# A change to a kernel

A Trainium2 kernel in raw Bass. Each change is traced through the code before it is run; then its result is given, and at the end why.

## The inputs

From the reference program:

~~~python
kernel_name = 'mk_flamingo_gated_d4_seqx_r8_b4f111'
~~~

The reference program's inputs, by name, type and shape:

~~~text
x: float32 [16, 128, 128]
ctx_1024: float32 [16, 128, 128]
mask_BxS2_bk0: bool [16, 128]
mask_Bx1xSxS2_ik1: int32 [16, 1, 128, 128]
mask_Bx1x1xS2_ik0: int32 [16, 1, 1, 128]
g_xattn: float32 [4]
g_ffn: float32 [4]
L0_xattn_ln_x_g: float32 [128]
L0_xattn_ln_x_b: float32 [128]
L0_xattn_ln_l_g: float32 [128]
L0_xattn_ln_l_b: float32 [128]
L0_xattn_q_gamma: float32 [64]
L0_xattn_k_gamma: float32 [64]
L0_xattn_W_q: float32 [128, 128]
L0_xattn_W_kv: float32 [128, 256]
L0_xattn_W_out: float32 [128, 128]
L0_xattn_b_out: float32 [128]
L0_ffn_gate_weight: float32 [16, 128]
L0_ffn_expert_up: float32 [16, 128, 64]
L0_ffn_expert_down: float32 [16, 64, 128]
L0_ffn_shared_up: float32 [128, 256]
L0_ffn_shared_down: float32 [256, 128]
L1_xattn_Wq: float32 [128, 1024]
L1_xattn_Wk: float32 [128, 1024]
L1_xattn_Wv: float32 [128, 1024]
L1_xattn_Wo: float32 [1024, 128]
L1_xattn_bo: float32 [128]
L1_ffn_W_fc: float32 [512, 128]
L1_ffn_b_fc: float32 [512]
L1_ffn_A_fc: float32 [16, 128]
L1_ffn_B_fc: float32 [512, 16]
L1_ffn_W_proj: float32 [128, 512]
L1_ffn_b_proj: float32 [128]
L1_ffn_A_proj: float32 [16, 512]
L1_ffn_B_proj: float32 [128, 16]
L2_xattn_Wq: float32 [128, 128]
L2_xattn_bq: float32 [128]
L2_xattn_Wk: float32 [128, 128]
L2_xattn_bk: float32 [128]
L2_xattn_Wv: float32 [128, 128]
L2_xattn_bv: float32 [128]
L2_xattn_Wo: float32 [128, 128]
L2_xattn_bo: float32 [128]
L2_ffn_gate_w: float32 [8, 128]
L2_ffn_expert_w: float32 [8, 128, 128]
L2_ffn_expert_b: float32 [8, 128]
L2_ffn_combine_w: float32 [128, 128]
L3_xattn_wq: float32 [128, 128]
L3_xattn_bq: float32 [128]
L3_xattn_wk: float32 [128, 128]
L3_xattn_bk: float32 [128]
L3_xattn_wv: float32 [128, 128]
L3_xattn_bv: float32 [128]
L3_xattn_wo: float32 [128, 128]
L3_xattn_bo: float32 [128]
L3_ffn_gate_weight: float32 [32, 128]
L3_ffn_e_score_correction_bias: float32 [32]
L3_ffn_experts_gate_up: float32 [32, 128, 128]
L3_ffn_experts_down: float32 [32, 128, 64]
L3_ffn_shared_gate_w: float32 [128, 128]
L3_ffn_shared_up_w: float32 [128, 128]
L3_ffn_shared_down_w: float32 [128, 128]
~~~

## The kernel

This version passes the check below. Parts that the changes do not touch are left out, as marked.

~~~python
import concourse.bass as bass
from concourse import mybir
from contextlib import ExitStack
F32 = mybir.dt.float32
BF16 = mybir.dt.bfloat16
I32 = mybir.dt.int32
U8 = mybir.dt.uint8
ALU = mybir.AluOpType
ACT = mybir.ActivationFunctionType
AX = mybir.AxisListType
P = 128
NB = 16
T = NB * P
GB = 4
NG = NB // GB
GT = GB * P
LN_EPS = 1e-5
MASKED = -float(2.0 ** 100)
ROUND = 12582912.0
COLS = ["ln_x_g", "ln_x_b", "ln_l_g", "ln_l_b", "q_gamma", "k_gamma", "b_out0", "bo1", "b_proj",
        "bq2", "bk2", "bq3", "bk3"]
COL = {n: i for i, n in enumerate(COLS)}
C_BFC = len(COLS)
# ... lines 24 to 31 stand in the diff
        for j in range(per):
            step(i, j)
    with eng.Fori(first, n_outer) as i:
        for j in range(per):
            step(i, j)
    for j in range(longest_lag):
        step(n_outer, j)
def back(i, j, lag, per, n_outer):
    j -= lag
    while j < 0:
        i, j = i - 1, j + per
    if isinstance(i, int) and not 0 <= i < n_outer:
        return None
    return i, j
def wait_count(eng, sem, n):
    if isinstance(n, int) and n <= 0:
        return
    eng.wait_ge(sem, n)
class Kernel:
    def __init__(self, nc, ctx, dram, out):
        self.nc, self.ctx, self.dram, self.out = nc, ctx, dram, out
        self.psum = ctx.enter_context(nc.psum_tensor("psum", [P, 8, 512], F32))
        self.bank = [self.psum[:, i, :] for i in range(8)]
        sb = self.sb
        self.x = sb("x", [P, T])
        self.xnt = sb("xnt", [P, T])
        self.ctx_tok = sb("ctx_tok", [P, T])
        self.ctxt = sb("ctxt", [P, T])
        self.big = [sb(f"big{i}", [P, T]) for i in range(3)]
        self.negb = sb("negb", [P, T])
        self.mask16 = self.negb[:, 0:T // 2].bitcast(BF16)
        self.ident = sb("ident", [P, P])
        self.headmask8 = sb("headmask8", [P, 16])
        self.headmask64 = sb("headmask64", [P, 2])
# ... lines 66 to 72 stand in the diff
        self.mask3p = sb("mask3p", [96, 2, P], BF16)
        self.cols = sb("cols", [P, NCOL])
        self.rows = sb("rows", [P, NROW])
        self.gate = sb("gate", [P, 8])
        self.gbias = sb("gbias", [P, 8])
        self.mv = sb("mv", [P, NB * 2])
        self.bn = sb("bn", [P, 2 * 6])
        self.x_new = sb("x_new", [P, 2, P])
        self.mv_new = sb("mv_new", [P, 2, 2])
        self.rstd = sb("rstd", [P, 5 * NB])
        self.mask0 = sb("mask0", [P, T], U8)
        self.mask2 = sb("mask2", [P, T], I32)
        self.w = {}
        self.sels = sb("sels", [P, 2048], BF16)
        self.combt = sb("combt", [P, T], BF16)
# ... lines 88 to 94 stand in the diff
        one = self.nc.alloc_semaphore(name)
        self.own.append(one)
        return one
    def stage(self, make, *args, **named):
        self.own = []
        make(self, *args, **named)
        for one in self.own:
            self.nc.gpsimd.sem_clear(one)
        for one in self.cleared:
            self.nc.release_semaphore(one)
        self.cleared = self.own
    def set_full_mask(self, dve, stepped, done):
        dve.tensor_scalar(self.mask16, self.mask2[:, :], 0.0, MASKED, ALU.is_equal, ALU.mult).then_inc(done, 1)
    def full_mask_rows(self, b):
        return self.ident16[:, :], self.mask16[:, b * P:(b + 1) * P]
    def set_key_mask(self, dve, stepped, done):
# ... lines 111 to 122 left out
        dve.sem_inc(done, 1)
    def key_mask_rows(self, b):
        return self.pick[:, b, :], self.mask3p[:, 0, :]
    def col(self, name):
        return self.cols[:, COL[name]:COL[name] + 1]
class Arena:
    def __init__(self, k):
        self.k, self.at = k, 0
    def take(self, words, pattern=None, **sizes):
        a = self.k.work[:, self.at:self.at + words]
        self.at += words
        assert self.at <= 13 * 1024, self.at
        return a.rearrange(pattern, **sizes) if pattern else a
# ... lines 136 to 159 left out
def load_and_constants(k):
# ... lines 161 to 174 left out
    with nc.Block() as block:
        @block.sync
        def _(sp):
            for dst, name in early_loads:
                src = d[name]
                sp.dma_start(dst[:, :], src).then_inc(early, 16)
            sp.dma_start(k.mask0[:, :], d["mask0"].broadcast_to([P, T])).then_inc(k.late[0], 16)
            sp.dma_start(k.ctxt[:, :], d["ctxt"]).then_inc(ctxt_loaded, 16)
# ... lines 183 to 185 left out
        def _(pool):
            pool.memset(k.ident[:, :], 0.0).then_inc(made, 1)
# ... lines 188 to 207 left out
            for part in range(3):
                pool.wait_ge(ones, 8 + part)
                pool.affine_select(out=k.pick[:, :, :], in_=k.pick[:, :, :], compare_op=ALU.not_equal,
                                   fill=1.0, base=-32 * part, pattern=[[-1, NB], [0, P]],
                                   channel_multiplier=1).then_inc(ones, 1)
            pool.wait_ge(made, 8)
            pool.tensor_copy(k.ident16[:, :], k.ident[:, :]).then_inc(ones, 1)
        @block.scalar
        def _(act):
            act.wait_ge(early, 64)
            act.activation(k.gate[:, :], k.rows[:, R_G:R_G + 8], ACT.Tanh).then_inc(tanh_done, 1)
        @block.vector
        def _(dve):
            dve.memset(k.gbias[:, :], 0.0).then_inc(conv, 1)
            dve.wait_ge(tanh_done, 1)
            dve.wait_ge(conv, 1)
            for s, name in k.tail_bias.items():
                dve.tensor_tensor(k.gbias[:, s:s + 1], k.gate[:, s:s + 1], k.col(name), ALU.mult)\
                   .then_inc(conv, 1)
            dve.wait_ge(early, 64)
# ... lines 228 to 234 stand in the diff
            dve.tensor_reduce(k.headmask4[:, :], k.headmask8[:, :].rearrange("p (g i) -> p i g", g=4), AX.X,
                              ALU.add).then_inc(conv, 1)
def load_into_free(k, block, pairs):
    @block.sync
    def _(sp):
        sp.wait_ge(k.late[2], k.late_count[2])
        for dst, src in pairs:
            sp.dma_start(dst[:, :], src).then_inc(k.late[3], 16)
            k.late_count[3] += 16
def normalise(k, tag, src, dst, dst_t=None, gain=None, bias=None, stats=False, twice=False, loads=()):
# ... lines 245 to 247 left out
    mv = k.mv[:, :].rearrange("p (b two) -> p b two", two=2)
    var, std, r, t, r2 = (k.rstd[:, n * NB:(n + 1) * NB] for n in range(5))
    with nc.Block() as block:
# ... lines 251 to 253 left out
        def _(dve):
            done = [0]
            def link(ins):
                done[0] += 1
                ins.then_inc(chain, 1)
                dve.wait_ge(chain, done[0])
            if stats:
                bn = k.work[:, 12 * 1024:12 * 1024 + 6 * NB].rearrange("p (b c) -> p b c", b=NB)
# ... lines 262 to 290 left out
        def _(act):
# ... lines 292 to 296 left out
            if dst_t is not None:
                for g in range(NG):
                    act.wait_ge(turned, g + 1)
                    act.activation(dst_t[:, g * GT:(g + 1) * GT], k.bank[g][:, :], ACT.Identity,
                                   scale=gain if gain is not None else 1.0,
                                   bias=bias if bias is not None else 0.0).then_inc(copied, 1)
# ... lines 303 to 311 left out
def residual(k, dve, sub, b, psum, added, stated, slot, n):
    xb = k.x[:, bass.ds(b * P, P)]
    if sub == 7:
        dve.tensor_tensor(xb, psum, xb, ALU.add).then_inc(added, 1)
        return
    new, bn, mean_var = k.x_new[:, slot, :], k.bn[:, 6 * slot:6 * slot + 6], k.mv_new[:, slot, :]
    dve.tensor_tensor(new, psum, xb, ALU.add).then_inc(added, 1)
    dve.wait_ge(added, n + 1)
    dve.bn_stats(bn, new).then_inc(stated, 1)
    dve.wait_ge(stated, 2 * n + 1)
    dve.tensor_scalar(xb, new, 1.0, None, ALU.mult)
    dve.bn_aggr(mean_var, bn).then_inc(stated, 1)
    dve.wait_ge(stated, 2 * n + 2)
    dve.tensor_scalar(k.mv[:, bass.ds(b * 2, 2)], mean_var, 1.0, None, ALU.mult)
def l0_queries_keys_values(k, lat_t, ctxn_t, qn, kl, kc, v):
    nc, bank = k.nc, k.bank
    a = Arena(k)
    sq = a.take(2 * 3 * P, "p (n c) -> p n c", n=2)
    total, root, inv = (a.take(12, "p (n h) -> p n h", n=2) for _ in range(3))
    normed = a.take(2 * 3 * P, "p (n c) -> p n c", n=2)
    S = {n: k.sem("l0p_" + n) for n in
         ("proj", "sq", "total", "root", "guard", "inv", "scaled", "turn", "copied")}
    wq, wkv = k.w["wq0"], k.w["wkv0"]
    def heads(x):
        return x.rearrange("p (h c) -> p h c", c=64)
    with nc.Block() as block:
# ... lines 338 to 341 left out
        def _(pe):
            pe.wait_ge(k.late[0], k.late_count[0])
            for n in range(NB + 2):
                if n < NB:
                    own, other, s = bank[n % 2], bank[2 + n % 2], slice(n * P, (n + 1) * P)
# ... lines 347 to 416 left out
    nc, bank, sub = k.nc, k.bank, 0
    a = Arena(k)
    qm = a.take(2 * 256, "p (n h c) -> p n h c", n=2, h=2)
    prob = a.take(2 * 512, "p (n c) -> p n c", n=2)
    probt = a.take(2 * 512, "p (n c) -> p n c", n=2)
    nmax = a.take(4, "p (n h) -> p n h", n=2)
    rsum = a.take(4, "p (n h) -> p n h", n=2)
    rinv = a.take(4, "p (n h) -> p n h", n=2)
    on = a.take(P)
    ot = a.take(P)
    yt = a.take(P)
    S = {n: k.sem("l0a_" + n) for n in
         ("qm", "score", "mask", "max", "exp", "turn", "pt", "pv", "inv", "on", "tail1", "ot",
          "proj", "yt", "tail2", "added", "stated")}
    per = 2
    def num(i, j):
        return i * per + j
    tail = Tail(k, S, sub, num, on, ot, yt, k.w["wo0"], 6)
# ... lines 435 to 528 left out
        self.k, self.S, self.sub, self.num = k, S, sub, num
        self.on, self.ot, self.yt, self.wo = on, ot, yt, wo
        self.turned, self.proj, self.back = k.bank[5], k.bank[proj_bank], k.bank[7]
# ... lines 532 to 570 left out
def small_head_attention(k, tag, sub, names, bias_q, bias_k, bv, bo, mask_rows, set_mask, weights_of):
    nc, bank, psum = k.nc, k.bank, k.psum
    a = Arena(k)
    qt = a.take(2 * GT, "p (n c) -> p n c", n=2)
    kt = a.take(2 * GT, "p (n c) -> p n c", n=2)
# ... lines 576 to 578 left out
    prob = a.take(2 * T, "p (n c) -> p n c", n=2)
    probt = a.take(4 * 512, "p (n c) -> p n c", n=4)
    nmax = a.take(2 * 16, "p (n h) -> p n h", n=2)
    rinv = a.take(P)
    ot = a.take(2 * P, "p (n c) -> p n c", n=2)
    bn = a.take(6)
    wq, wk, wv, wo = (k.w[n] for n in names)
    scale = 8.0 ** -0.5
    S = {n: k.sem(f"{tag}_" + n) for n in
         ("setup", "stepped", "zero", "proj", "k", "q", "v", "km", "vp", "score", "max", "sub", "exp", "turn", "pt", "pv",
          "inv", "on", "out", "added", "stated", "xb")}
# ... lines 590 to 597 left out
    with nc.Block() as block:
# ... lines 599 to 601 left out
            def project(g, which, out):
                s = slice(g * GT, (g + 1) * GT)
                if which == 0:
                    mm = pe.matmul(out[:, :], wk[:, :], k.ctxt[:, s], start=True, stop=True)
                elif which == 1:
                    mm = pe.matmul(out[:, :], wq[:, :], k.xnt[:, s], start=True, stop=True)
                else:
                    for b in range(GB):
                        mm = pe.matmul(out[:, b * P:(b + 1) * P],
                                       k.ctxt[:, (g * GB + b) * P:(g * GB + b + 1) * P], wv[:, :],
                                       start=True, stop=True)
                mm.then_inc(S["proj"], 1)
            def score(b):
                c, q = b % 2, qt[:, (b // GB) % 2, (b % GB) * P:(b % GB + 1) * P]
                for half in range(2):
                    if b:
                        pe.wait_ge(S["sub"], 2 * b - 1 + half)
                    for g in (2 * half, 2 * half + 1):
                        lhs, rhs = mask_rows(b)
                        pe.matmul(bank[g][:, :].rearrange("p (i c) -> p i c", i=4), lhs,
                                  rhs.unsqueeze(1).broadcast_to([rhs.shape[0], 4, P]),
                                  start=True, stop=False)
                pe.wait_ge(S["q"], b // GB + 1)
                pe.wait_ge(S["km"], b + 1)
                for g in range(4):
                    r = slice(32 * g, 32 * g + 32)
                    mm = pe.matmul(bank[g][:, :], q[r, :], km[r, c, :, :].rearrange("p i c -> p (i c)"),
                                   start=False, stop=True)
                mm.then_inc(S["score"], 1)
            def turn(b, g):
                n = 4 * b + g
                if g % 2 == 0:
                    pe.wait_ge(S["exp"], 2 * b + g // 2 + 1)
                if n >= 2:
                    pe.wait_ge(S["pt"], n - 1)
                for i in range(4):
                    h = 4 * g + i
                    mm = pe.transpose(bank[4 + g % 2][:, i * P:(i + 1) * P],
                                      prob[:, b % 2, h * P:(h + 1) * P], k.ident[:, :])
                mm.then_inc(S["turn"], 1)
            def gather(b):
                pe.wait_ge(S["vp"], b + 1)
                if b:
                    pe.wait_ge(S["on"], b)
                for g in range(4):
                    pe.wait_ge(S["pt"], 4 * b + g + 1)
                    for i in range(4):
                        r, h = slice(32 * i, 32 * i + 32), 4 * g + i
                        pe.matmul(bank[6][r, 0:P], vp[:, b % 2, h * 32:(h + 1) * 32],
                                  probt[:, g, i * P:(i + 1) * P],
                                  start=(g == 0), stop=False, skip_group_check=True)
                    for i in range(4):
                        r = slice(32 * i, 32 * i + 32)
                        mm = pe.matmul(bank[6][r, P:2 * P], k.ones8[:, g, :],
                                       probt[:, g, i * P:(i + 1) * P],
                                       start=False, stop=(g == 3), skip_group_check=True)
                mm.then_inc(S["pv"], 1)
# ... lines 659 to 691 left out
        def _(pool):
            xv = k.x[:, :].rearrange("p (b c) -> p b c", b=NB)
            pool.memset(vp[:, :, :], 0.0).then_inc(S["zero"], 1)
            for b in range(NB + 1):
# ... lines 696 to 704 left out
                if b:
# ... lines 706 to 712 left out
                    src = vr[:, (m // GB) % 2, (m % GB) * P:(m % GB + 1) * P]
# ... lines 714 to 721 left out
        def _(act):
            def evict(g, which, src):
                if which == 0:
                    act.activation(kt[:, g % 2, :], src[:, :], ACT.Identity, bias=bias_k).then_inc(S["k"], 1)
                elif which == 1:
                    act.activation(qt[:, g % 2, :], src[:, :], ACT.Identity, scale=scale, bias=bias_q)\
                       .then_inc(S["q"], 1)
                else:
                    act.activation(vr[:, g % 2, :], src[:, :], ACT.Copy).then_inc(S["v"], 1)
# ... lines 731 to 733 left out
            for b in range(NB):
                for half in range(2):
                    act.wait_ge(S["sub"], 2 * b + half + 1)
                    p = prob[:, b % 2, half * 1024:(half + 1) * 1024]
                    act.activation(p, p, ACT.Exp).then_inc(S["exp"], 1)
                for g in range(4):
                    act.wait_ge(S["turn"], 4 * b + g + 1)
                    act.activation(probt[:, g, :], bank[4 + g % 2][:, :], ACT.Copy).then_inc(S["pt"], 1)
# ... lines 742 to 745 left out
        def _(dve):
            gate = k.gate[:, sub:sub + 1]
            def residual_of(b):
                xb = k.x[:, b * P:(b + 1) * P]
                dve.wait_ge(S["out"], b + 1)
                dve.scalar_tensor_tensor(out=xb, in0=bank[7][:, 0:P], scalar=gate, in1=xb, op0=ALU.mult,
                                         op1=ALU.add).then_inc(S["added"], 1)
                dve.wait_ge(S["added"], b + 1)
                dve.bn_stats(bn, xb).then_inc(S["stated"], 1)
                dve.wait_ge(S["stated"], 2 * b + 1)
                dve.bn_aggr(k.mv[:, 2 * b:2 * b + 2], bn).then_inc(S["stated"], 1)
            def normalise_of(b):
                dve.wait_ge(S["pv"], b + 1)
                dve.reciprocal(rinv, bank[6][:, P:2 * P]).then_inc(S["inv"], 1)
                dve.wait_ge(S["inv"], b + 1)
                dve.tensor_tensor(ot[:, b % 2, :], bank[6][:, 0:P], rinv, ALU.mult).then_inc(S["on"], 1)
            dve.wait_ge(k.late[weights_of], k.late_count[weights_of])
            set_mask(dve, S["stepped"], S["setup"])
            dve.wait_ge(S["xb"], 1)
            for b in range(NB):
                dve.wait_ge(S["score"], b + 1)
# ... lines 767 to 770 left out
                if b >= 2:
                    dve.wait_ge(S["turn"], 4 * (b - 1))
                for half in range(2):
                    s = psum[:, 2 * half:2 * half + 2, :].rearrange("p n (i c) -> p (n i) c", i=4)
                    dve.wait_ge(S["max"], 2 * b + half + 1)
                    dve.tensor_tensor(prob[:, b % 2, half * 1024:(half + 1) * 1024]
                                      .rearrange("p (h c) -> p h c", c=P), s,
                                      nmax[:, b % 2, 8 * half:8 * half + 8].unsqueeze(2)
                                      .broadcast_to([P, 8, P]), ALU.add).then_inc(S["sub"], 1)
                if b >= 2:
                    residual_of(b - 2)
                if b >= 1:
                    normalise_of(b - 1)
# ... lines 784 to 953 stand in the diff
    a = Arena(k)
    h1 = a.take(2 * GT, "p (n c) -> p n c", n=2)
    h2 = a.take(2 * GT, "p (n c) -> p n c", n=2)
    h3 = a.take(2 * GT, "p (n c) -> p n c", n=2)
    yt = a.take(GT)
    total = a.take(2 * GT, "p (n c) -> p n c", n=2)
    new, bn, mean_var = a.take(GT), a.take(6 * GB, "p (b c) -> p b c", b=GB), a.take(2 * GB)
    S = {n: k.sem(f"{tag}_" + n) for n in
         ("up", "act", "summed", "second", "made_dve", "made_act", "down", "yt", "tail", "added", "stated", "stored")}
# ... lines 963 to 968 left out
    def wait_hidden(eng, g, j):
        if by_dve[j]:
            eng.wait_ge(S["made_dve"], g * NV + sum(by_dve[:j + 1]))
        else:
            eng.wait_ge(S["made_act"], g * (J - NV) + j + 1 - sum(by_dve[:j + 1]))
# ... lines 974 to 976 left out
    with nc.Block() as block:
        @block.tensor
        def _(pe):
            def step(i, j):
# ... lines 981 to 991 left out
                if one_down and (at := back(i, j, 2, J, NG)) and at[1] == J - 1:
                    pe.wait_ge(S["summed"], (at[0] + 1) * (J - 1))
                    wait_count(pe, S["yt"], at[0])
                    pe.matmul(bank[6][:, :], tiles[0][4], total[:, (J - 1) % 2, :], start=True,
                              stop=True).then_inc(S["down"], 1)
                if not one_down and (at := back(i, j, 2, J, NG)):
                    n, m = at[0] * J + at[1], at[1] % 2
                    wait_hidden(pe, *at)
                    if at[1] == 0:
                        wait_count(pe, S["yt"], at[0])
                    pe.matmul(bank[6][:, :], tiles[at[1]][4], h3[:, m, :], start=(at[1] == 0),
                              stop=(at[1] == J - 1)).then_inc(S["down"], 1)
                if (at := back(i, j, 3, J, NG)) and at[1] == J - 1:
                    pe.wait_ge(S["yt"], at[0] + 1)
                    wait_count(pe, S["added"], at[0])
# ... lines 1007 to 1009 left out
                    mm.then_inc(S["tail"], 1)
            peeled(pe, NG, J, step, 3)
        @block.scalar
        def _(act):
            def step(i, j):
                if (at := back(i, j, 2, J, NG)) and at[1] == J - 1:
                    act.wait_ge(S["down"], (at[0] + 1) * (1 if one_down else J))
                    wait_count(act, S["tail"], at[0])
                    act.activation(yt, bank[6][:, :], ACT.Identity, scale=k.gate[:, sub:sub + 1],
                                   bias=k.gbias[:, sub:sub + 1]).then_inc(S["yt"], 1)
                if at := back(i, j, 0, J, NG):
                    n, m = at[0] * J + at[1], at[1] % 2
                    _, bias, _, sel, _ = tiles[at[1]]
                    act.wait_ge(S["up"], n + 1)
                    if by_dve[at[1]]:
                        wait_last_hidden(act, at)
                        act.activation(h1[:, m, :], bank[m][:, :], function,
                                       bias=bias if bias is not None else 0.0).then_inc(S["act"], 1)
                    else:
                        wait_count(act, S["down"], n + 1 - free(at[1]))
                        act.activation(h3[:, m, :], bank[m][:, :], function,
                                       bias=bias if bias is not None else 0.0)\
                           .then_inc(S["made_act"], 1)
            peeled(act, NG, J, step, 3)
        @block.vector
        def _(dve):
            experts = sum(t[3] is not None for t in tiles)
            def step(i, j):
                if at := back(i, j, 0, J, NG):
# ... lines 1039 to 1050 left out
                    elif by_dve[t]:
# ... lines 1052 to 1059 left out
                        else:
                            src = bank[4 + m] if sel is not None else bank[2 + m]
# ... lines 1062 to 1078 left out
                        dve.tensor_tensor(xg, bank[7][:, :], xg, ALU.add).then_inc(S["added"], 1)
                    else:
                        dve.tensor_tensor(new, bank[7][:, :], xg, ALU.add).then_inc(S["added"], 1)
# ... lines 1082 to 1109 left out
def route(k, tag, E, groups, top_groups, top, kind, gate_w, rbias=None, factor=1.0, width=64,
          weights_of=0):
    nc, bank = k.nc, k.bank
# ... lines 1113 to 1115 left out
    def take():
        return a.take(TE, "p (t e) -> p t e", t=NB)
# ... lines 1118 to 1126 left out
    S = {n: k.sem(f"{tag}_" + n) for n in
         ("logit", "st", "turn", "chain", "exp", "parts", "turn2", "comb", "sel")}
    with nc.Block() as block:
# ... lines 1130 to 1166 left out
        def _(dve):
            done = [0]
            def link(ins):
                done[0] += 1
                ins.then_inc(S["chain"], 1)
                dve.wait_ge(S["chain"], done[0])
# ... lines 1173 to 1187 left out
            def choose(chosen, val, n, count, same, spare):
# ... lines 1189 to 1196 left out
                src, o = same, 1
                while o < n:
# ... lines 1199 to 1201 left out
                    src, o, spare = dst, 2 * o, spare[::-1]
# ... lines 1203 to 1259 left out
def prepare_l1(k):
    nc, bank = k.nc, k.bank
# ... lines 1262 to 1267 left out
    with nc.Block() as block:
        @block.vector
        def _(dve):
            done = [0]
            def link(ins):
                done[0] += 1
# ... lines 1274 to 1280 stand in the diff
                   .then_inc(peaked, 1)
            dve.wait_ge(reduced, 1)
            link(dve.tensor_reduce(turned_max, bank[2][0:2, 0:P], AX.X, ALU.max))
            dve.tensor_scalar(spread[0:2, :], k.ident[0:2, 0:2], turned_max, None, ALU.mult)\
# ... lines 1285 to 1301 left out
        def _(pe):
# ... lines 1303 to 1309 left out
            pe.transpose(bank[2][0:2, 0:P], peak, k.ident[:, :]).then_inc(reduced, 1)
# ... lines 1311 to 1313 left out
def build(nc, dram, out, stages=8):
    ctx = ExitStack()
    with ctx:
# ... lines 1317 to 1329 left out
        if stages > 1:
            k.stage(normalise, "n1", k.x, k.xn, k.xnt)
            k.stage(route, "r0", 16, 4, 2, 4, "sigmoid", w["gate0"][:, :], factor=2.5, width=64)
            tiles = [(cut("up0", j), None, None, k.sels[:, j * P:(j + 1) * P], cut("down0", j))
                     for j in range(8)]
            tiles += [(cut("sup0", j), None, None, None, cut("sdown0", j)) for j in range(2)]
            k.stage(feed_forward, "f0", 1, tiles, ACT.Silu)
        g3u3 = [(w["g3"], dram["g3"]), (w["u3"], dram["u3"])]
# ... lines 1338 to 1345 stand in the diff
                     for j in range(4)]
            k.stage(feed_forward, "f1", 3, tiles, ACT.Gelu)
        if stages > 4:
            k.stage(normalise, "n4", k.x, k.xn, k.xnt)
            k.stage(small_head_attention, "a2", 4, ("wq2", "wk2", "wv2", "wo2"), k.col("bq2"), k.col("bk2"),
                    k.rows[:, R_BV2:R_BV2 + P], k.gated_bo[:, 0, :], k.full_mask_rows, k.set_full_mask, 2)
# ... lines 1352 to 1376 left out
def layout(i):
# ... lines 1378 to 1399 left out
        "wo1": tiles(a["L1_xattn_Wo"]),
# ... lines 1401 to 1415 left out
    cols = [a["L0_xattn_ln_x_g"], a["L0_xattn_ln_x_b"], a["L0_xattn_ln_l_g"], a["L0_xattn_ln_l_b"],
            np.concatenate([a["L0_xattn_q_gamma"]] * 2), np.concatenate([a["L0_xattn_k_gamma"]] * 2),
            a["L0_xattn_b_out"], a["L1_xattn_bo"], a["L1_ffn_b_proj"],
            a["L2_xattn_bq"], a["L2_xattn_bk"], a["L3_xattn_bq"], a["L3_xattn_bk"]]
    cols += list(a["L1_ffn_b_fc"].reshape(4, P)) + list(a["L2_ffn_expert_b"])
# ... lines 1421 to 1427 stand in the diff
    import numpy as np
    import concourse.bacc as bacc
    from concourse.bass_utils import run_bass_kernel_spmd
    nc = bacc.Bacc("TRN2", target_bir_lowering=False, num_devices=1)
# ... lines 1432 to 1439 left out
~~~

## The check

Each version is built for the chip and then run in the instruction-level simulator with its race detector on. The run must end, and the outputs must be finite and agree with the reference within bounds. A version can fail by a data race, a semaphore race, a deadlock, NaN or inf, wrong values, a read of memory that it has not written, or a refusal by the build. The simulator fills memory that was never written with NaN and refuses most reads of bytes that still belong to an earlier tile.

## Change 1, to the kernel above

~~~diff
--- before.py
+++ after.py
@@ -24,8 +24,8 @@
 C_EB = C_BFC + 4
 NCOL = C_EB + 8
 R_G, R_BV2, R_BV3, R_SB = 0, 8, 8 + P, 8 + 2 * P
-R_BO2, R_BO3 = R_SB + 32, R_SB + 32 + P
-NROW = R_BO3 + P
+R_BO2, R_BO3, R_BO1 = R_SB + 32, R_SB + 32 + P, R_SB + 32 + 2 * P
+NROW = R_BO1 + P
 def peeled(eng, n_outer, per, step, longest_lag):
     first = 1 + -(-longest_lag // per)
     for i in range(first):
@@ -66,7 +66,7 @@
         self.headmask4 = sb("headmask4", [P, 4])
         self.ones8 = sb("ones8", [P, 4, 32])
         self.ident16 = sb("ident16", [P, P], BF16)
-        self.gated_bo = sb("gated_bo", [P, 2, P])
+        self.gated_bo = sb("gated_bo", [P, 3, P])
         self.pick = sb("pick", [96, NB, P], BF16)
         self.mask3i = sb("mask3i", [96, P], I32)
         self.mask3f = sb("mask3f", [96, 2, P])
@@ -88,7 +88,7 @@
         self.own, self.cleared = [], []
         self.work = sb("work", [P, 13 * 1024])
         self.xn = self.work[:, 0:T]
-        self.tail_bias = {0: "b_out0", 2: "bo1", 3: "b_proj"}
+        self.tail_bias = {0: "b_out0", 3: "b_proj"}
     def sb(self, name, shape, dt=F32):
         return self.ctx.enter_context(self.nc.sbuf_tensor(name, shape, dt))
     def sem(self, name):
@@ -228,7 +228,7 @@
             dve.tensor_scalar(k.col("q_gamma"), k.col("q_gamma"), 0.125, None, ALU.mult).then_inc(conv, 1)
             for name in ("bq2", "bq3"):
                 dve.tensor_scalar(k.col(name), k.col(name), 8.0 ** -0.5, None, ALU.mult).then_inc(conv, 1)
-            for n, (row, sub) in enumerate(((R_BO2, 4), (R_BO3, 6))):
+            for n, (row, sub) in enumerate(((R_BO2, 4), (R_BO3, 6), (R_BO1, 2))):
                 dve.tensor_scalar(k.gated_bo[:, n, :], k.rows[:, row:row + P], k.gate[:, sub:sub + 1], None,
                                   ALU.mult).then_inc(conv, 1)
             dve.wait_ge(made, 8)
@@ -784,170 +784,246 @@
             residual_of(NB - 2)
             normalise_of(NB - 1)
             residual_of(NB - 1)
-def wide_attention(k, tag, q_src, k_src, v_src, out_t=None):
-    nc, bank, sub = k.nc, k.bank, 2
+def wide_attention(k, tag, out_t):
+    nc, bank, psum, sub = k.nc, k.bank, k.psum, 2
     a = Arena(k)
-    vs = a.take(2 * P, "p (n c) -> p n c", n=2)
-    qk = a.take(2 * 512, "p (n c) -> p n c", n=2)
-    v = a.take(4 * 256, "p (n c) -> p n c", n=4)
-    prob = a.take(2 * 512, "p (n h c) -> p n h c", n=2, h=4)
-    probt = a.take(2 * 512, "p (n c) -> p n c", n=2)
-    ot = a.take(2 * 256, "p (n c) -> p n c", n=2)
-    nmax = a.take(8, "p (n h) -> p n h", n=2)
-    rsum = a.take(8, "p (n h) -> p n h", n=2)
-    rinv = a.take(8, "p (n h) -> p n h", n=2)
-    yt = a.take(P)
+    qt = a.take(2 * 1024, "p (n c) -> p n c", n=2)
+    kt = a.take(2 * 1024, "p (n c) -> p n c", n=2)
+    v = a.take(2 * 1024, "p (n c) -> p n c", n=2)
+    prob = a.take(2 * 2048, "p (n h c) -> p n h c", n=2, h=16)
+    probt = a.take(4 * 512, "p (n c) -> p n c", n=4)
+    nmax = a.take(32, "p (n h) -> p n h", n=2)
+    rsum = a.take(32, "p (n h) -> p n h", n=2)
+    rinv = a.take(32, "p (n h) -> p n h", n=2)
+    bn = a.take(6)
+    ot = k.big[2][:, :].rearrange("p (n c) -> p n c", n=2)
+    wq, wk, wv, wo = (k.w[n] for n in ("wq1", "wk1", "wv1", "wo1"))
     S = {n: k.sem(f"{tag}_" + n) for n in
-         ("vs", "projqk", "projv", "qk", "v", "score", "max", "exp", "inv", "norm", "turn", "pt",
-          "pv", "ot", "out", "done", "yt", "tail", "added", "stated")}
-    wq, wk, wv, wo = (k.w[n] for n in ("wq1", "wk1", "wv1", "wo1"))
-    CH = 4
-    per, outer = 2 * CH, NB // 2
-    def seq(i, j):
-        return i * 2 + j // CH
+         ("xb", "fill", "fillv", "kq", "v", "score", "max", "sub", "exp", "sum", "inv", "norm", "turn",
+          "pt", "pv", "ot", "out", "read", "stated")}
+    U = 2 * NB
+    def tokens(u):
+        return slice((u % NB) * P, (u % NB + 1) * P)
+    def q_src(u):
+        return (k.xnt if u < NB else out_t)[:, tokens(u)]
+    def k_src(u):
+        return (k.ctxt if u < NB else out_t)[:, tokens(u)]
+    def v_src(u):
+        return (k.ctxt if u < NB else k.xnt)[:, tokens(u)]
     with nc.Block() as block:
         @block.tensor
         def _(pe):
-            def step(i, j):
-                if at := back(i, j, 0, per, outer):
-                    n, b, c = at[0] * per + at[1], seq(*at), at[1] % CH
-                    wait_count(pe, S["qk"], n)
-                    for t in range(2):
-                        w = slice((2 * c + t) * P, (2 * c + t + 1) * P)
-                        pe.matmul(bank[0][:, t * P:(t + 1) * P], wq[:, w], q_src[:, bass.ds(b * P, P)],
-                                  start=True, stop=True)
-                        mm = pe.matmul(bank[0][:, (2 + t) * P:(3 + t) * P], wk[:, w],
-                                       k_src[:, bass.ds(b * P, P)], start=True, stop=True)
-                    mm.then_inc(S["projqk"], 1)
-                    wait_count(pe, S["v"], n)
-                    pe.wait_ge(S["vs"], b + 1)
-                    pe.matmul(bank[1][:, 0:256], vs[:, at[1] // CH, :], wv[:, c * 256:(c + 1) * 256],
-                              start=True, stop=True).then_inc(S["projv"], 1)
-                if at := back(i, j, 1, per, outer):
-                    n, m = at[0] * per + at[1], at[1] % 2
-                    pe.wait_ge(S["qk"], n + 1)
-                    wait_count(pe, S["exp"], n * 4)
-                    for t in range(2):
-                        for half in range(2):
-                            r, c = 64 * half, t * P
-                            mm = pe.matmul(bank[2 + half][:, c:c + P],
-                                           qk[r:r + 64, m, t * P:(t + 1) * P],
-                                           qk[r:r + 64, m, (2 + t) * P:(3 + t) * P],
-                                           start=True, stop=True)
-                    mm.then_inc(S["score"], 1)
-                if at := back(i, j, 2, per, outer):
-                    n, m = at[0] * per + at[1], at[1] % 2
-                    pe.wait_ge(S["norm"], n + 1)
-                    wait_count(pe, S["pt"], n)
-                    for h in range(4):
-                        mm = pe.transpose(bank[4][:, h * P:(h + 1) * P], prob[:, m, h, :],
-                                          k.ident[:, :])
+            def fill(u, n, out):
+                w, src = (wk, k_src(u)) if n < 2 else (wq, q_src(u))
+                for c in range(4):
+                    at = (n % 2) * 512 + c * P
+                    mm = pe.matmul(out[:, c * P:(c + 1) * P], w[:, at:at + P], src, start=True, stop=True)
+                mm.then_inc(S["fill"], 1)
+            def fill_values(u, j, out):
+                pe.matmul(out[:, :], v_src(u), wv[:, j * 512:(j + 1) * 512], start=True, stop=True)\
+                  .then_inc(S["fillv"], 1)
+            def score(u, half):
+                if u:
+                    pe.wait_ge(S["sub"], 2 * u - 1 + half)
+                pe.wait_ge(S["kq"], 4 * u + 4)
+                for c in range(4):
+                    for r in range(2):
+                        rows, at = slice(64 * r, 64 * r + 64), half * 512 + c * P
+                        mm = pe.matmul(bank[2 * half + r][:, c * P:(c + 1) * P], qt[rows, u % 2, at:at + P],
+                                       kt[rows, u % 2, at:at + P], start=True, stop=True)
+                mm.then_inc(S["score"], 1)
+            def turn(u, half):
+                pe.wait_ge(S["norm"], 2 * u + half + 1)
+                for t in (2 * half, 2 * half + 1):
+                    if t == 0:
+                        pe.wait_ge(S["v"], 2 * u + 2)
+                    elif t == 1 and u:
+                        pe.wait_ge(S["ot"], 2 * u)
+                    elif t > 1:
+                        pe.wait_ge(S["pt"], 4 * u + t - 1)
+                    for n in range(4):
+                        c, r = 2 * t + n // 2, n % 2
+                        mm = pe.transpose(bank[4 + t % 2][:, n * P:(n + 1) * P],
+                                          prob[:, u % 2, 8 * half + 4 * r + c % 4, :], k.ident[:, :])
                     mm.then_inc(S["turn"], 1)
-                if at := back(i, j, 3, per, outer):
-                    n, m = at[0] * per + at[1], at[1] % 2
-                    pe.wait_ge(S["pt"], n + 1)
-                    pe.wait_ge(S["v"], n + 1)
-                    wait_count(pe, S["ot"], n)
-                    for t in range(2):
-                        for half in range(2):
-                            h, slot = 2 * t + half, 2 * half + t
-                            mm = pe.matmul(bank[6][64 * half:64 * half + 64, t * P:(t + 1) * P],
-                                           v[:, at[1] % 4, h * 64:(h + 1) * 64],
-                                           probt[:, m, slot * P:(slot + 1) * P], start=True, stop=True)
-                    mm.then_inc(S["pv"], 1)
-                if at := back(i, j, 4, per, outer):
-                    n, b, c, m = at[0] * per + at[1], seq(*at), at[1] % CH, at[1] % 2
-                    pe.wait_ge(S["ot"], n + 1)
-                    if c == 0:
-                        wait_count(pe, S["yt" if out_t is None else "done"], b)
-                    for t in range(2):
-                        w = slice((2 * c + t) * P, (2 * c + t + 1) * P)
-                        mm = pe.matmul(bank[7][:, 0:P], wo[:, w], ot[:, m, t * P:(t + 1) * P],
-                                       start=(c == 0 and t == 0), stop=(c == CH - 1 and t == 1))
-                    mm.then_inc(S["out"], 1)
-                if out_t is None and (at := back(i, j, 5, per, outer)) and at[1] % CH == CH - 1:
-                    b = seq(*at)
-                    pe.wait_ge(S["yt"], b + 1)
-                    wait_count(pe, S["added"], b)
-                    pe.transpose(bank[5][:, 0:P], yt, k.ident[:, :]).then_inc(S["tail"], 1)
-            peeled(pe, outer, per, step, 6)
+            def gather(u, half):
+                out = bank[6 - half]
+                pe.wait_ge(S["pt"], 4 * u + 2 * half + 2)
+                if half == 0:
+                    pe.wait_ge(S["v"], 2 * u + 2)
+                    if u:
+                        pe.wait_ge(S["ot"], 2 * u - 1)
+                else:
+                    pe.wait_ge(S["pt"], 4 * u + 4)
+                for c in range(4):
+                    t, n = 2 * half + c // 2, 2 * (c % 2)
+                    for r in range(2):
+                        h = 2 * (4 * half + c) + r
+                        mm = pe.matmul(out[64 * r:64 * r + 64, c * P:(c + 1) * P],
+                                       v[:, u % 2, h * 64:(h + 1) * 64],
+                                       probt[:, t, (n + r) * P:(n + r + 1) * P], start=True, stop=True)
+                mm.then_inc(S["pv"], 1)
+            def project(u):
+                pe.wait_ge(S["ot"], 2 * u + 2)
+                if u + 1 < U:
+                    pe.wait_ge(S["v"], 2 * u + 3)
+                else:
+                    pe.wait_ge(S["read"], u)
+                for c in range(8):
+                    one, other = wo[:, c * P:(c + 1) * P], ot[:, u % 2, c * P:(c + 1) * P]
+                    if u >= NB:
+                        one, other = other, one
+                    mm = pe.matmul(bank[7][:, 0:P], one, other, start=(c == 0), stop=(c == 7))
+                mm.then_inc(S["out"], 1)
+            for n in range(4):
+                fill(0, n, bank[4 + n])
+            for u in range(U + 2):
+                ahead = u + 1 < U
+                if u < U:
+                    score(u, 0)
+                if u >= 2:
+                    project(u - 2)
+                if u < U:
+                    score(u, 1)
+                if ahead:
+                    if u >= 2:
+                        pe.wait_ge(S["read"], u - 1)
+                    elif u == 1:
+                        pe.wait_ge(S["v"], 1)
+                    fill(u + 1, 0, bank[7])
+                if 1 <= u <= U:
+                    turn(u - 1, 0)
+                if ahead:
+                    pe.wait_ge(S["kq"], 4 * u + 5)
+                    fill(u + 1, 1, bank[7])
+                if 1 <= u <= U:
+                    turn(u - 1, 1)
+                if ahead:
+                    pe.wait_ge(S["kq"], 4 * u + 6)
+                    fill(u + 1, 2, bank[7])
+                if 1 <= u <= U:
+                    gather(u - 1, 0)
+                if ahead:
+                    pe.wait_ge(S["kq"], 4 * u + 7)
+                    fill(u + 1, 3, bank[7])
+                if 1 <= u <= U:
+                    gather(u - 1, 1)
+                if u < U:
+                    if ahead:
+                        pe.wait_ge(S["kq"], 4 * u + 8)
+                    else:
+                        pe.wait_ge(S["read"], u - 1)
+                    fill_values(u, 0, bank[7])
+                    if u:
+                        pe.wait_ge(S["pt"], 4 * u - 1)
+                    fill_values(u, 1, bank[4])
         @block.gpsimd
         def _(pool):
-            def step(i, j):
-                if j % CH == 0:
-                    b, c = seq(i, j), j // CH
-                    wait_count(pool, S["projv"], (b - 1) * CH)
-                    pool.tensor_copy(vs[:, c, :], v_src[:, bass.ds(b * P, P)]).then_inc(S["vs"], 1)
-            peeled(pool, outer, per, step, 0)
+            xv = k.x[:, :].rearrange("p (b c) -> p b c", b=NB)
+            pool.tensor_tensor(xv, xv, k.gated_bo[:, 2, :].unsqueeze(1).broadcast_to([P, NB, P]), ALU.add)\
+                .then_inc(S["xb"], 1)
+            for u in range(U):
+                for half in range(2):
+                    pool.wait_ge(S["inv"], 2 * u + half + 1)
+                    h = slice(8 * half, 8 * half + 8)
+                    pool.tensor_tensor(prob[:, u % 2, h, :], prob[:, u % 2, h, :],
+                                       rinv[:, u % 2, h].unsqueeze(2).broadcast_to([P, 8, P]), ALU.mult)\
+                        .then_inc(S["norm"], 1)
         @block.scalar
         def _(act):
-            def step(i, j):
-                if at := back(i, j, 0, per, outer):
-                    n = at[0] * per + at[1]
-                    act.wait_ge(S["projv"], n + 1)
-                    wait_count(act, S["pv"], n - 3)
-                    act.activation(v[:, at[1] % 4, :], bank[1][:, 0:256], ACT.Copy).then_inc(S["v"], 1)
-                if at := back(i, j, 2, per, outer):
-                    n, m = at[0] * per + at[1], at[1] % 2
-                    act.wait_ge(S["turn"], n + 1)
-                    wait_count(act, S["pv"], n - 1)
-                    act.activation(probt[:, m, :], bank[4][:, :], ACT.Copy).then_inc(S["pt"], 1)
-                if at := back(i, j, 1, per, outer):
-                    n, m = at[0] * per + at[1], at[1] % 2
-                    act.wait_ge(S["max"], n + 1)
-                    wait_count(act, S["turn"], n - 1)
-                    for h in range(4):
-                        c = (h % 2) * P
-                        act.activation(prob[:, m, h, :], bank[2 + h // 2][:, c:c + P], ACT.Exp,
-                                       bias=nmax[:, m, h:h + 1],
-                                       accum_out=rsum[:, m, h:h + 1]).then_inc(S["exp"], 1)
-                if out_t is None and (at := back(i, j, 4, per, outer)) and at[1] % CH == CH - 1:
-                    b = seq(*at)
-                    act.wait_ge(S["out"], (b + 1) * CH)
-                    wait_count(act, S["tail"], b)
-                    act.activation(yt, bank[7][:, 0:P], ACT.Identity, scale=k.gate[:, sub:sub + 1],
-                                   bias=k.gbias[:, sub:sub + 1]).then_inc(S["yt"], 1)
-            peeled(act, outer, per, step, 5)
+            def evict(u, n, src):
+                act.wait_ge(S["fill"], 4 * u + n + 1)
+                at = slice((n % 2) * 512, (n % 2) * 512 + 512)
+                if n < 2:
+                    act.activation(kt[:, u % 2, at], src[:, :], ACT.Copy).then_inc(S["kq"], 1)
+                else:
+                    act.activation(qt[:, u % 2, at], src[:, :], ACT.Copy, scale=0.125).then_inc(S["kq"], 1)
+            def exponential(u, half):
+                act.wait_ge(S["sub"], 2 * u + half + 1)
+                p = prob[:, u % 2, 8 * half:8 * half + 8, :]
+                act.activation(p, p, ACT.Exp).then_inc(S["exp"], 1)
+            def keep_turned(u, t):
+                act.wait_ge(S["turn"], 4 * u + t + 1)
+                act.activation(probt[:, t, :], bank[4 + t % 2][:, :], ACT.Copy).then_inc(S["pt"], 1)
+            def keep_gathered(u, half):
+                act.wait_ge(S["pv"], 2 * u + half + 1)
+                act.activation(ot[:, u % 2, half * 512:(half + 1) * 512], bank[6 - half][:, :], ACT.Copy)\
+                   .then_inc(S["ot"], 1)
+            for n in range(4):
+                evict(0, n, bank[4 + n])
+            for u in range(U + 1):
+                ahead, behind = u + 1 < U, u >= 1
+                if u < U:
+                    exponential(u, 0)
+                if ahead:
+                    evict(u + 1, 0, bank[7])
+                if behind:
+                    keep_turned(u - 1, 0)
+                    keep_turned(u - 1, 1)
+                if ahead:
+                    evict(u + 1, 1, bank[7])
+                if behind:
+                    keep_turned(u - 1, 2)
+                    keep_turned(u - 1, 3)
+                if ahead:
+                    evict(u + 1, 2, bank[7])
+                if u < U:
+                    exponential(u, 1)
+                if behind:
+                    keep_gathered(u - 1, 0)
+                if ahead:
+                    evict(u + 1, 3, bank[7])
+                if behind:
+                    keep_gathered(u - 1, 1)
+                if u < U:
+                    for j, src in enumerate((bank[7], bank[4])):
+                        act.wait_ge(S["fillv"], 2 * u + j + 1)
+                        act.activation(v[:, u % 2, j * 512:(j + 1) * 512], src[:, :], ACT.Copy)\
+                           .then_inc(S["v"], 1)
         @block.vector
         def _(dve):
-            def step(i, j):
-                if at := back(i, j, 0, per, outer):
-                    n, m = at[0] * per + at[1], at[1] % 2
-                    dve.wait_ge(S["projqk"], n + 1)
-                    wait_count(dve, S["score"], n - 1)
-                    dve.tensor_copy(qk[:, m, :], bank[0][:, :]).then_inc(S["qk"], 1)
-                if at := back(i, j, 1, per, outer):
-                    n, m = at[0] * per + at[1], at[1] % 2
-                    dve.wait_ge(S["score"], n + 1)
-                    wait_count(dve, S["exp"], (n - 1) * 4)
-                    dve.tensor_reduce(nmax[:, m, :].rearrange("p (half t) -> p half t", half=2),
-                                      k.psum[:, 2:4, 0:256]
-                                      .rearrange("p half (t c) -> p half t c", t=2),
-                                      AX.X, ALU.max, negate=True).then_inc(S["max"], 1)
-                if at := back(i, j, 3, per, outer):
-                    n, m = at[0] * per + at[1], at[1] % 2
-                    dve.wait_ge(S["pv"], n + 1)
-                    wait_count(dve, S["out"], n - 1)
-                    dve.tensor_copy(ot[:, m, :], bank[6][:, 0:256]).then_inc(S["ot"], 1)
-                if at := back(i, j, 1, per, outer):
-                    n, m = at[0] * per + at[1], at[1] % 2
-                    dve.wait_ge(S["exp"], (n + 1) * 4)
-                    dve.reciprocal(rinv[:, m, :], rsum[:, m, :]).then_inc(S["inv"], 1)
-                    dve.wait_ge(S["inv"], n + 1)
-                    dve.tensor_tensor(prob[:, m, :, :], prob[:, m, :, :],
-                                      rinv[:, m, :].unsqueeze(2).broadcast_to([P, 4, P]), ALU.mult)\
-                       .then_inc(S["norm"], 1)
-                if (at := back(i, j, 4, per, outer)) and at[1] % CH == CH - 1 and out_t is not None:
-                    b = seq(*at)
-                    dve.wait_ge(S["out"], (b + 1) * CH)
-                    dve.scalar_tensor_tensor(out=out_t[:, bass.ds(b * P, P)], in0=bank[7][:, 0:P],
-                                             scalar=k.col("bo1"), in1=k.xnt[:, bass.ds(b * P, P)],
-                                             op0=ALU.add, op1=ALU.add).then_inc(S["done"], 1)
-                if (at := back(i, j, 5, per, outer)) and at[1] % CH == CH - 1 and out_t is None:
-                    b = seq(*at)
-                    dve.wait_ge(S["tail"], b + 1)
-                    residual(k, dve, sub, b, bank[5][:, 0:P], S["added"], S["stated"], 0, b)
-            peeled(dve, outer, per, step, 6)
+            def maximum(u, half):
+                dve.wait_ge(S["score"], 2 * u + half + 1)
+                s = psum[:, 2 * half:2 * half + 2, :].rearrange("p n (i c) -> p (n i) c", i=4)
+                h = slice(8 * half, 8 * half + 8)
+                dve.tensor_reduce(nmax[:, u % 2, h], s, AX.X, ALU.max, negate=True).then_inc(S["max"], 1)
+                if u >= 2:
+                    dve.wait_ge(S["turn"], 4 * (u - 2) + 2 * half + 2)
+                dve.wait_ge(S["max"], 2 * u + half + 1)
+                dve.tensor_tensor(prob[:, u % 2, h, :], s,
+                                  nmax[:, u % 2, h].unsqueeze(2).broadcast_to([P, 8, P]), ALU.add)\
+                   .then_inc(S["sub"], 1)
+            def total(u, half):
+                h = slice(8 * half, 8 * half + 8)
+                dve.wait_ge(S["exp"], 2 * u + half + 1)
+                dve.tensor_reduce(rsum[:, u % 2, h], prob[:, u % 2, h, :], AX.X, ALU.add).then_inc(S["sum"], 1)
+                dve.wait_ge(S["sum"], 2 * u + half + 1)
+                dve.reciprocal(rinv[:, u % 2, h], rsum[:, u % 2, h]).then_inc(S["inv"], 1)
+            def finish(u):
+                b = u % NB
+                dve.wait_ge(S["out"], u + 1)
+                if u < NB:
+                    dve.scalar_tensor_tensor(out=out_t[:, tokens(u)], in0=bank[7][:, 0:P], scalar=k.col("bo1"),
+                                             in1=k.xnt[:, tokens(u)], op0=ALU.add, op1=ALU.add)\
+                       .then_inc(S["read"], 1)
+                    return
+                xb = k.x[:, tokens(u)]
+                dve.scalar_tensor_tensor(out=xb, in0=bank[7][:, 0:P], scalar=k.gate[:, sub:sub + 1], in1=xb,
+                                         op0=ALU.mult, op1=ALU.add).then_inc(S["read"], 1)
+                dve.wait_ge(S["read"], u + 1)
+                dve.bn_stats(bn, xb).then_inc(S["stated"], 1)
+                dve.wait_ge(S["stated"], 2 * b + 1)
+                dve.bn_aggr(k.mv[:, 2 * b:2 * b + 2], bn).then_inc(S["stated"], 1)
+            dve.wait_ge(S["xb"], 1)
+            for u in range(U + 2):
+                if u < U:
+                    maximum(u, 0)
+                if u >= 2:
+                    finish(u - 2)
+                if u < U:
+                    maximum(u, 1)
+                    total(u, 0)
+                    total(u, 1)
 def feed_forward(k, tag, sub, tiles, function, one_down=False):
     nc, bank = k.nc, k.bank
     J = len(tiles)
@@ -1274,7 +1350,6 @@
                 ins.then_inc(chain, 1)
                 dve.wait_ge(chain, done[0])
             dve.wait_ge(k.late[1], k.late_count[1])
-            link(dve.tensor_scalar(k.w["wq1"][:, :], k.w["wq1"][:, :], 0.125, None, ALU.mult))
             dve.memset(ones, 1.0)
             for n, w in enumerate((wfc, wproj)):
                 dve.tensor_reduce(peak[:, n:n + 1], w[:, :], AX.X, ALU.max, apply_absolute_value=True)\
@@ -1338,8 +1413,7 @@
         if stages > 2:
             k.stage(prepare_l1)
             k.stage(normalise, "n2", k.x, k.xn, k.xnt, loads=g3u3)
-            k.stage(wide_attention, "a1", k.xnt, k.ctxt, k.ctxt, k.big[0])
-            k.stage(wide_attention, "b1", k.big[0], k.big[0], k.xnt)
+            k.stage(wide_attention, "ab1", k.big[0])
         if stages > 3:
             k.stage(normalise, "n3", k.x, k.xn, k.xnt)
             tiles = [(cut("wfc", j), k.cols[:, C_BFC + j:C_BFC + j + 1], None, None, cut("wproj", j))
@@ -1421,7 +1495,7 @@
     d["cols"] = np.ascontiguousarray(np.stack(cols, axis=1))
     gates = np.stack([a["g_xattn"], a["g_ffn"]], axis=1).reshape(8)
     row = np.concatenate([gates, a["L2_xattn_bv"], a["L3_xattn_bv"], a["L3_ffn_e_score_correction_bias"],
-                          a["L2_xattn_bo"], a["L3_xattn_bo"]])
+                          a["L2_xattn_bo"], a["L3_xattn_bo"], a["L1_xattn_bo"]])
     d["rows"] = np.ascontiguousarray(np.broadcast_to(row, (P, NROW)))
     return {n: np.ascontiguousarray(v) for n, v in d.items()}
 def kernel(**inputs):
~~~

### Trace

1. Inventory, in diff order.
- Hunks 1-2: `R_BO1` starts at `R_SB + 32 + 2 * P`, NROW grows by 128, and `gated_bo` has 3 rows.
- Hunk 3: `tail_bias` loses key 2.
- Hunk 4: a third `gated_bo` product on DVE, incrementing `conv`.
- Hunk 5: `wide_attention` is rewritten. One unrolled stage covers U = 32 units, using banks 0-7, the Arena, `big[2]` as `ot`, 19 semaphores and a Pool bias add into `x`.
- Hunk 6: the 0.125 scaling of `wq1` is removed from `prepare_l1`.
- Hunk 7: one stage call with `big[0]` replaces two.
- Hunk 8: `L1_xattn_bo` is appended to `rows`.

2. Constants. The row holds 8+128+128+32+128+128+128 values, so the new part starts at `R_SB+32+256`, which is `R_BO1`. `conv` loses one bias increment and gains one product increment, so its later total is unchanged. The products follow `wait_ge(tanh_done, 1)` and `wait_ge(early, 64)`, so gate and rows are written. Row growth is 512 bytes in each of two tensors; the full SBUF total cannot be formed.

3. Arena: 2048·3 + 4096 + 2048 + 32·3 + 6 = 12390 words, below 13312. `ot` is 2·1024 = 2048 words, exactly `big[2]`. Does something live in `big[2]`, such as `g3` or `u3`, loaded during "n2"? The lines that place them are left out, so this stays open with no printed evidence of a clash.

4. Head layout. `fill` puts weight chunk 4·half+c at column half·512+c·128. Rows 64r of it are head 2(4·half+c)+r. `score` writes bank 2·half+r, column block c, and DVE flattens that to prob slot 8·half+4r+c. `turn` for t=3, n=2: c=7, r=0, slot 8+0+3=11, placed at probt[3] block 2. `gather` for half 1, c=3, r=0: t=3, n=2, h=14. Chunk 7, r=0 is head 14, so they agree. `ot` column half·512+c·128 is `wo` chunk 4·half+c, also matching.

5. Projection direction. For u<16, `matmul(wo, ot)` yields channels by tokens, fitting `out_t`. For u≥16 the operands swap and yield tokens by channels, fitting `x`. `x + gate·bo + gate·out` equals the old gated result, and the first half still adds `bo1` ungated. The 0.125 now sits in the `qt` eviction through `scale=0.125`; the Trainium skill's ScalarE page gives func(scale·in+bias), so the value is kept.

6. Bank 7. `fill(0,3)` is evicted before `score(0,0)` passes kq≥4. At u=0 `fill(1,0)` is therefore free to write. At u=1, v≥1 covers `fill_values(0,0)`. At u=10, `project(8)` waits v≥19, the eviction of `fill_values(9,0)`; `fill(11,0)` waits read≥9, which is `finish(8)`; the next fills wait kq≥45, 46, 47, and values wait kq≥48. At u=31 values wait read≥30, `finish(29)`. `project(30)` waits v≥63 and `project(31)` waits read≥31. Each reader is finished before its bank is rewritten.

7. Banks 4-6, unit 10. `turn` t=0 waits v≥22 (bank 4 values evicted). t=1 waits ot≥20 (bank 5 of unit 9). t=2 and t=3 wait pt≥41 and 42. `gather` half 0 waits ot≥19 for bank 6; half 1 waits pt≥44, so bank 5's t=3 is copied. `fill_values(u,1)` waits pt≥4u-1, the t=2 copy of unit u-1. Unit 0 inherits evicted banks through kq≥4.

8. Banks 0-3. `score(u,0)` waits sub≥2u-1 and `score(u,1)` waits sub≥2u, the subtraction of the same banks one unit earlier. The two row tiles r=0 and r=1 go to different banks, which the PSUM page of the Trainium skill requires for concurrent row tiles. Within `gather` each output is one start/stop matmul, and `project` opens only one group, so cleared written-bits harm nothing.

9. SBUF reuse. Could `evict(u+1)` overwrite `kt`/`qt` still read by `score(u-1)`? The eviction waits for `fill(u+1)`, issued later on TensorE; the TensorE page says matmuls complete in program order. The same order protects `v` (`gather(u-2)` precedes `fill_values(u)`), `probt` (`gather(u-1)` precedes `turn(u)`) and `ot` (`project(u-2)` precedes `gather(u)`). For `prob`, u=10, half 1 waits turn≥36, the end of `turn(8,1)`. That also implies `norm(8,1)` ended, so `rinv` may be rewritten.

10. DVE to Pool: `total` waits exp, then sum before the reciprocal; Pool waits inv, so the unnormalised `prob` has been fully read. The next `rsum` write comes behind the old reciprocal and behind the `sum` waits of the unit between, which cover that reciprocal. `finish` waits read≥u+1 before `bn_stats`, and stated≥2b+1 before `bn_aggr`.

11. Deadlock question, iteration u. PE `score(u,0)` needs older subs and kq≥4u+4, the evictions of unit u's fills, which ACT makes before its iteration u. DVE does `maximum(u,0)`, then `finish(u-2)`, which needs `project(u-2)`, itself needing ot≥2u-2 and v≥2u-1 from ACT iteration u-1. PE then scores half 1 and fills. ACT evicts fill 0 and copies turns 0 and 1. PE fill 1 precedes `turn(u-1,1)`, matching ACT evict 1 then copies 2 and 3. `exponential(u,1)` waits for `maximum(u,1)`, which needs no later ACT work. `turn(u-1,1)` needs norm≥2u, fed by `exponential(u-1,1)` in the preceding ACT iteration. Then gather 0, fill 3, gather 1 match ACT's order. No cycle.

12. Ends: ACT runs to u=32 for `keep_gathered(31)`; PE and DVE run to 33 for `project(31)` and `finish(31)`. Counts are ot=64, out=32, read=32.

13. Crossing the halves. `fill(16,0)` at u=15 reads `out_t` block 0 after waiting read≥14; block m at u=15+m needs m+1 and has 14+m. Values of the second half read `xnt`, never rewritten here. Pool's `x` addition is awaited by `xb≥1` before any DVE write to `x`.

14. `prepare_l1`: the removed `link` shortens a count kept in `done`, so DVE's own waits adjust. A wait on `chain` elsewhere would be in left-out lines. The late[1] wait remains before the stage barrier, so `wq1` is loaded.

15. Weighing: no printed line yields a fault. The riskiest new access is the bank 7 rotation among fills, values and projection, closed by `pe.wait_ge(S["read"], u - 1)` and the v≥2u+3 wait. The remaining doubt is the unseen tenancy of `big[2]`. The forecast is a pass.

Verdict before the run: it passes the check (chance of passing: 77 in 100).

### Result

The version passed the check. It also gave the right result on a Trainium2 chip.

## Why change 1 passed

A near version failed with a data race:

~~~text
PsumBankConflict: PSUM bank conflict (core 0): PE WRITE(psum) and the earlier DVE READ(psum) both use PSUM bank 7, partitions 0-31, and nothing orders them: the earlier instruction is DVE instruction #907 and engine PE is only synchronized with DVE instructions through #906.
[cut]
~~~

From that version to this one:

~~~diff
--- before.py
+++ after.py
@@ -868,4 +868,6 @@
                 if u + 1 < U:
                     pe.wait_ge(S["v"], 2 * u + 3)
+                else:
+                    pe.wait_ge(S["read"], u)
                 for c in range(8):
                     one, other = wo[:, c * P:(c + 1) * P], ot[:, u % 2, c * P:(c + 1) * P]
~~~

Bank 7 has many users: key/query fills, the first value fill and the projections, emptied by ScalarE or VectorE. For `u + 1 < U`, `project(u)` waits `v >= 2 * u + 3`, the eviction of `fill_values(u + 1, 0)`. That fill sits behind a `read >= u` wait, directly or through `fill(u + 2, 0)`, so `finish(u - 1)` has also read the bank.

The last projection has no such successor. At the 32nd unit, `project(31)` directly follows `project(30)` as user of the bank, and `finish(30)` must read it in between. Only the `else` branch, `pe.wait_ge(S["read"], u)`, covers this: it asks for 31, and `finish(30)` raises `read` from 30 to 31.

The near version lacks exactly those two lines. There `project(31)` waits only `ot >= 64`, which says nothing about `finish(30)`. The message reports a PE write against DVE read #907 in bank 7, with PE synchronized only through #906; the pair is likely `project(31)` and the `scalar_tensor_tensor` of `finish(30)`. The deciding rule is in the message, and the PSUM page agrees: TensorE and VectorE accesses to one bank and quadrant must be ordered.

The trace in hindsight. The forecast was right. Step 6 decided it: it took the tail apart from the middle and found `project(31)` waiting `read >= 31`, the very wait the near version lacks. Step 15 repeats the bank 7 rotation as the riskiest place but names the other two waits, not this one. Recounted: 12390 Arena words, 19 semaphores, `v >= 63` for `project(30)`, `turn >= 36` for unit 10, final counts `ot` 64, `out` 32 and `read` 32. The pass settles the doubt of step 3 over what lives in `big[2]` and that of step 14 over waits on `chain`; both rested on left-out lines.

To carry over. When an unrolled pipeline shares one PSUM bank among several producers, recheck the last units: where the intermediate fill that carried the ordering is no longer issued, the final write needs another wait that covers the previous reader, as `pe.wait_ge(S["read"], u)` does here.
